# Pre-LN attention/FFN block: split loading of the first two sequences and a dedicated pipeline tail for the last sequence

A Trainium2 kernel in raw Bass, reviewed for correctness before it was run.

## The reference

~~~python
import numpy as np
import jax
import jax.numpy as jnp
def _softmax(x, axis=-1):
    return jax.nn.softmax(x, axis=axis)
def _gelu(x):
    return jax.nn.gelu(x, approximate=True)
def _silu(x):
    return jax.nn.silu(x)
def _sigmoid(x):
    return jax.nn.sigmoid(x)
def _layernorm(x, axis=-1, eps=1e-05):
    m = jnp.mean(x, axis=axis, keepdims=True)
    v = jnp.var(x, axis=axis, keepdims=True)
    return (x - m) / jnp.sqrt(v + eps)
def _scatter_add(tgt, idx, src, axis=0):
    return tgt.at[idx].add(src)
def _segment_sum(src, seg, n):
    return jax.ops.segment_sum(src, seg, n)
kernel_name = 'mk_seq_preln_d1_jaxref_r8_5135a7'
def setup_inputs(seed: int=0):
    np.random.seed(seed)
    _w = jnp.asarray
    def _L0_attn_setup():
        import math
        import jax, jax.numpy as jnp
        import numpy as np
        B, L, D_MODEL = (2, 256, 128)
        N_HEAD, HEAD_DIM = (16, 64)
        ATT_SCALE = 1.0
        key = jax.random.key(seed)
        ks = jax.random.split(key, 6)
        HD = N_HEAD * HEAD_DIM
        def xavier(k, fan_in, fan_out):
            lim = math.sqrt(6.0 / (fan_in + fan_out))
            return jax.random.uniform(k, (fan_in, fan_out), jnp.float32, -lim, lim)
        return {'x': jax.random.normal(ks[0], (B, L, D_MODEL), jnp.float32), 'Wq': xavier(ks[1], D_MODEL, HD), 'bq': jnp.zeros((HD,), jnp.float32), 'Wk': xavier(ks[2], D_MODEL, HD), 'bk': jnp.zeros((HD,), jnp.float32), 'Wv': xavier(ks[3], D_MODEL, HD), 'bv': jnp.zeros((HD,), jnp.float32), 'Wo': xavier(ks[4], HD, D_MODEL), 'bo': jax.random.uniform(ks[5], (D_MODEL,), jnp.float32, -1.0 / math.sqrt(HD), 1.0 / math.sqrt(HD))}
    _L0_attn_in = _L0_attn_setup()
    def _L0_ffn_setup():
        import jax, jax.numpy as jnp
        import numpy as np
        BLOCK = 16
        _GRID = jnp.array([0.0, 0.5, 1.0, 1.5, 2.0, 3.0, 4.0, 6.0], dtype=jnp.float32)
        _MID = jnp.array([0.25, 0.75, 1.25, 1.75, 2.5, 3.5, 5.0], dtype=jnp.float32)
        def fp4_quant_dequant(x):
            shape = x.shape
            xb = x.reshape(shape[:-1] + (shape[-1] // BLOCK, BLOCK))
            scale = jnp.max(jnp.abs(xb), axis=-1, keepdims=True) / 6.0
            scale = jnp.maximum(scale, jnp.float32(1e-12))
            xn = xb / scale
            idx = jnp.searchsorted(_MID, jnp.abs(xn))
            q = _GRID[idx] * jnp.sign(xn) * scale
            return q.reshape(shape)
        def fp4_linear(x, w):
            xq = fp4_quant_dequant(x)
            wq = fp4_quant_dequant(w)
            return jnp.einsum('bsk,nk->bsn', xq, wq)
        key = jax.random.key(seed)
        k1, k2, k3, k4 = jax.random.split(key, 4)
        H, I = (128, 352)
        x = jax.random.normal(k1, (4, 512, H), dtype=jnp.float32)
        w_gate = jax.random.normal(k2, (I, H), dtype=jnp.float32) * 0.02
        w_up = jax.random.normal(k3, (I, H), dtype=jnp.float32) * 0.02
        w_down = jax.random.normal(k4, (H, I), dtype=jnp.float32) * 0.02
        return {'x': x, 'w_gate': w_gate, 'w_up': w_up, 'w_down': w_down}
    _L0_ffn_in = _L0_ffn_setup()
    _d = {'L0_attn_x': _L0_attn_in['x'], 'L0_attn_Wq': _L0_attn_in['Wq'], 'L0_attn_bq': _L0_attn_in['bq'], 'L0_attn_Wk': _L0_attn_in['Wk'], 'L0_attn_bk': _L0_attn_in['bk'], 'L0_attn_Wv': _L0_attn_in['Wv'], 'L0_attn_bv': _L0_attn_in['bv'], 'L0_attn_Wo': _L0_attn_in['Wo'], 'L0_attn_bo': _L0_attn_in['bo'], 'L0_ffn_w_gate': _L0_ffn_in['w_gate'], 'L0_ffn_w_up': _L0_ffn_in['w_up'], 'L0_ffn_w_down': _L0_ffn_in['w_down']}
    _x0 = _d['L0_attn_x']
    _d['L0_attn_x'] = jax.random.normal(jax.random.fold_in(jax.random.key(seed), 1), (32, 256, 128), dtype=_x0.dtype)
    del _x0
    return _d
def reference(L0_attn_x, L0_attn_Wq, L0_attn_bq, L0_attn_Wk, L0_attn_bk, L0_attn_Wv, L0_attn_bv, L0_attn_Wo, L0_attn_bo, L0_ffn_w_gate, L0_ffn_w_up, L0_ffn_w_down):
    def _L0_attn_ref(x, Wq, bq, Wk, bk, Wv, bv, Wo, bo):
        import math
        import jax, jax.numpy as jnp
        import numpy as np
        B, L, D_MODEL = (2, 256, 128)
        N_HEAD, HEAD_DIM = (16, 64)
        ATT_SCALE = 1.0
        b, l, _ = x.shape
        q = (x @ Wq + bq).reshape(b, l, N_HEAD, HEAD_DIM)
        k = (x @ Wk + bk).reshape(b, l, N_HEAD, HEAD_DIM)
        v = (x @ Wv + bv).reshape(b, l, N_HEAD, HEAD_DIM)
        scale = 1.0 / math.sqrt(HEAD_DIM ** ATT_SCALE)
        scores = jnp.einsum('blhd,bmhd->bhlm', q, k) * scale
        attn = jnp.einsum('bhlm,bmhd->blhd', scores, v)
        out = attn.reshape(b, l, N_HEAD * HEAD_DIM) @ Wo + bo
        return out
    def _L0_ffn_ref(x, w_gate, w_up, w_down):
        import jax, jax.numpy as jnp
        import numpy as np
        BLOCK = 16
        _GRID = jnp.array([0.0, 0.5, 1.0, 1.5, 2.0, 3.0, 4.0, 6.0], dtype=jnp.float32)
        _MID = jnp.array([0.25, 0.75, 1.25, 1.75, 2.5, 3.5, 5.0], dtype=jnp.float32)
        def fp4_quant_dequant(x):
            shape = x.shape
            xb = x.reshape(shape[:-1] + (shape[-1] // BLOCK, BLOCK))
            scale = jnp.max(jnp.abs(xb), axis=-1, keepdims=True) / 6.0
            scale = jnp.maximum(scale, jnp.float32(1e-12))
            xn = xb / scale
            idx = jnp.searchsorted(_MID, jnp.abs(xn))
            q = _GRID[idx] * jnp.sign(xn) * scale
            return q.reshape(shape)
        def fp4_linear(x, w):
            xq = fp4_quant_dequant(x)
            wq = fp4_quant_dequant(w)
            return jnp.einsum('bsk,nk->bsn', xq, wq)
        gate = fp4_linear(x, w_gate)
        y = fp4_linear(x, w_up)
        h = jax.nn.silu(gate) * y
        return fp4_linear(h, w_down)
    x = L0_attn_x
    x = x + _L0_attn_ref(_layernorm(x, axis=-1), L0_attn_Wq, L0_attn_bq, L0_attn_Wk, L0_attn_bk, L0_attn_Wv, L0_attn_bv, L0_attn_Wo, L0_attn_bo)
    x = x + _L0_ffn_ref(_layernorm(x, axis=-1), L0_ffn_w_gate, L0_ffn_w_up, L0_ffn_w_down)
    return x
_drawn_inputs = setup_inputs
def setup_inputs(seed=0):
    import zlib
    import numpy as np
    out = dict(_drawn_inputs(seed))
    spreads = {'L0_attn_bq': (0.0, 0.1), 'L0_attn_bk': (0.0, 0.1), 'L0_attn_bv': (0.0, 0.1)}
    factors = {'L0_attn_bo': 8.0, 'L0_ffn_w_gate': 8.0, 'L0_ffn_w_up': 8.0, 'L0_ffn_w_down': 8.0}
    for name, (base, spread) in spreads.items():
        noise = np.random.default_rng([zlib.crc32(name.encode()), seed]).standard_normal(out[name].shape)
        drawn = base * np.exp(spread * noise) if base else spread * noise
        out[name] = jnp.asarray(drawn.astype(out[name].dtype))
    for name, factor in factors.items():
        out[name] = (out[name] * factor).astype(out[name].dtype)
    return out
~~~

## The kernel before

This version passed the check below.

~~~python
from contextlib import ExitStack
import numpy as np
import concourse.bass as bass
from concourse import mybir
P = 128
EPS = 1e-5
BLOCK = 16
MAXQ = 6.0
FLOOR = 1e-12
TIES_DOWN = 1.0 - 2.0**-22
C0 = float(341 * 2**14)
C2_ROOT = float(np.sqrt(2.0**22 / 6.0))
HEAD_DIM = 64
ALU = mybir.AluOpType
ACT = mybir.ActivationFunctionType
F32 = mybir.dt.float32
F32R = mybir.dt.float32r
BF16 = mybir.dt.bfloat16
AX_X = mybir.AxisListType.X
def preln_block(nc, x, Wq, bq, Wk, bk, Wv, bv, Wo, bo, w_gate, w_up, w_down, out):
    NB, L, D = x.shape
    HD = Wq.shape[1]
    F = w_gate.shape[0]
    T = L // P
    NP = HD // P
    H = HD // HEAD_DIM
    NC = H // 4
    assert D == P and T == 2 and F <= 3 * P and F % BLOCK == 0 and NB % 2 == 0
    XW = T * D
    HW = T * F
    TAIL = F - P
    GT = (F + P - 1) // P
    LAST = F - (GT - 1) * P
    DOWN = 2 * GT * P
    WN = DOWN + F
    SCALE = float(HEAD_DIM) ** -0.5
    DEPTH = 4
    x_v = x.rearrange("b (p t) d -> p b (t d)", t=T)
    out_v = out.rearrange("b (p t) d -> b p (t d)", t=T)
    with ExitStack() as ctx:
        def sb(name, shape, dt=F32):
            return ctx.enter_context(nc.sbuf_tensor(name, shape, dt))
        def ps(name):
            return ctx.enter_context(nc.psum_tensor(name, [P, 512], F32))
        def sem(name):
            return ctx.enter_context(nc.semaphore(name))
        ident = sb("ident", [P, P])
        wqkv_in = [sb(f"w{n}_in", [P, HD]) for n in "qkv"]
        bias_in = sb("bias_in", [3 * NP, P])
        bias_T = sb("bias_T", [P, 3 * NP])
        w_last = sb("w_last", [P, 3, NP])
        wkv_T = [sb(f"w{n}_T", [P, NP, P]) for n in "kv"]
        wq_T = sb("wq_T", [P, H, P])
        wo_in = sb("wo_in", [P, H, D])
        A_T = sb("A_T", [P, H, P])
        B_hi = sb("B_hi", [P, H * D], F32R)
        B_lo = sb("B_lo", [P, H * D], F32R)
        bo_row = sb("bo_row", [P, D])
        ffn_in = sb("ffn_in", [P, WN])
        ffn_y = sb("ffn_y", [P, WN])
        ffn_sq = sb("ffn_sq", [P, WN], BF16)
        ffn_u = sb("ffn_u", [P, WN])
        ffn_q = sb("ffn_q", [P, WN])
        ffn_tail = sb("ffn_tail", [P, P])
        ffn_sc = sb("ffn_sc", [P, 4, WN // BLOCK])
        w_hi = [sb(f"w{n}_hi", [P, F], F32R) for n in "gu"]
        w_lo = [sb(f"w{n}_lo", [P, F], F32R) for n in "gu"]
        wd_T = sb("wd_T", [P, 3, D])
        x_all = sb("x_all", [P, NB * XW])
        half = sb("half", [P, T])
        eps = sb("eps", [P, T])
        minus = sb("minus", [P, T])
        table_out = sb("table_out", [P, T])
        stat1 = sb("stat1", [P, T, 6])
        mv1 = sb("mv1", [P, T, 2])
        var1 = sb("var1", [P, T])
        rstd1 = sb("rstd1", [P, T])
        shift1 = sb("shift1", [P, 2, T])
        xa = [sb(f"xa{s}", [P, T, D]) for s in range(2)]
        xa_T = [sb(f"xa_T{s}", [P, XW]) for s in range(2)]
        G_hi = sb("G_hi", [P, D], F32R)
        G_lo = sb("G_lo", [P, D], F32R)
        GB = sb("GB", [P, NC, 512])
        M_sb = sb("M_sb", [P, D])
        stat2 = sb("stat2", [P, T, 6])
        mv2 = sb("mv2", [P, T, 2])
        var2 = sb("var2", [P, T])
        rstd2 = sb("rstd2", [P, T])
        shift2 = sb("shift2", [P, 2, T])
        xn = sb("xn", [P, XW])
        xsc = sb("xsc", [P, 4, XW // BLOCK])
        xy = sb("xy", [P, XW])
        xsq = sb("xsq", [P, XW], BF16)
        xu = sb("xu", [P, XW])
        xq = sb("xq", [P, XW])
        xz = sb("xz", [P, XW])
        xz_hi = sb("xz_hi", [P, XW], F32R)
        xz_lo = sb("xz_lo", [P, XW], F32R)
        silu = sb("silu", [P, T, F])
        h = sb("h", [P, HW])
        hsc = sb("hsc", [P, 4, HW // BLOCK])
        hy = sb("hy", [P, HW])
        hsq = sb("hsq", [P, HW], BF16)
        hu = sb("hu", [P, HW])
        hq = sb("hq", [P, HW])
        hz = sb("hz", [P, HW])
        hz_T = sb("hz_T", [P, T, 3 * P])
        ps_gb = [ps("ps_gb0"), ps("ps_gb1")]
        ps_x = ps("ps_x")
        ps_m = ps("ps_m")
        ps_gate = ps("ps_gate")
        ps_up = ps("ps_up")
        ps_h = [ps("ps_h0"), ps("ps_h1")]
        X_T, GRAM = slice(0, XW), slice(XW, XW + D)
        b_banks = ps_gb + ps_h
        M_, O_ = slice(0, D), slice(D, D + XW)
        s_win = [sem(f"w{n}_loaded") for n in "qkvo"]
        s_wffn, s_misc = sem("w_ffn_in"), sem("bias_in_s")
        s_x0, s_xrest, s_bo = sem("x_first_in"), sem("x_rest_in"), sem("bo_in")
        s_zero, s_eye0, s_eye = sem("zeroed"), sem("eye_zeroed"), sem("eye_ready")
        s_biasp, s_wtp, s_wlast, s_wtc, s_bT = sem("bias_T_psum"), sem("wT_psum"), sem("w_last_copied"), sem("wT_centred"), sem("bias_T_s")
        s_wpad, s_qbias = sem("head_blocks_zeroed"), sem("wT_bias_copied")
        s_abp, s_as, s_bhi, s_blo = sem("AB_psum"), sem("A_copied"), sem("B_hi_copied"), sem("B_lo_copied")
        s_fq, s_fsq, s_fz, s_ftp, s_fts = (sem("ffn_quant_step"), sem("ffn_sq_ready"), sem("ffn_z_ready"),
                                           sem("ffn_T_psum"), sem("ffn_T_copied"))
        s_wlo, s_table, s_ones, s_bo0, s_pad = sem("ffn_lo_ready"), sem("silu_table_loaded"), sem("ones_set"), sem("bo_zeroed"), sem("ffn_rows_zeroed")
        s_st1, s_mv1, s_var1, s_rs1, s_sh1, s_xa = (sem("stat1_ready"), sem("mv1_ready"), sem("var1_ready"),
                                                    sem("rstd1_ready"), sem("shift1_ready"), sem("xa_ready"))
        s_gram, s_ghi, s_glo, s_xaT = sem("gram_psum"), sem("G_hi_ready"), sem("G_lo_ready"), sem("xa_T_ready")
        s_gbp, s_gbs, s_mp, s_ms = sem("GB_psum"), sem("GB_ready"), sem("M_psum"), sem("M_ready")
        s_o, s_x1 = sem("O_psum"), sem("x1_ready")
        s_st2, s_mv2, s_var2, s_rs2, s_sh2, s_xn = (sem("stat2_ready"), sem("mv2_ready"), sem("var2_ready"),
                                                    sem("rstd2_ready"), sem("shift2_ready"), sem("xn_ready"))
        s_xq, s_xy, s_xsq, s_xz = sem("x_quant_step"), sem("xy_ready"), sem("xsq_ready"), sem("xz_ready")
        s_zTp, s_zhi, s_zlo = sem("xz_T_psum"), sem("xz_hi_ready"), sem("xz_lo_ready")
        s_gu, s_silu, s_h = sem("gate_up_psum"), sem("silu_ready"), sem("h_ready")
        s_hq, s_hy, s_hsq, s_hz = sem("h_quant_step"), sem("hy_ready"), sem("hsq_ready"), sem("hz_ready")
        s_hTp, s_hT, s_dn = sem("hz_T_psum"), sem("hz_T_ready"), sem("down_psum")
        s_out, s_stored = sem("out_ready"), sem("out_stored")
        def w_banks(n):
            return ps_h if n == 1 else ps_gb
        def after(eng, s, n, per=1, k=None):
            if isinstance(n, int) and n < 0:
                return
            eng.wait_ge(s, n * per + (per if k is None else k))
        def have(n):
            return not isinstance(n, int) or 0 <= n < NB
        def blocks(ap):
            return ap.rearrange("p (n b) -> p n b", b=BLOCK)
        def per_block(ap, width):
            return ap.unsqueeze(2).to_broadcast([P, width // BLOCK, BLOCK])
        def seq(b, at=0, width=XW):
            return x_all[:, bass.ds(b * XW + at, width)]
        def pipeline(eng, body):
            for i in range(DEPTH):
                body(i, i % 2)
            with eng.Fori(DEPTH, NB - 2, 2) as i:
                body(i, 0)
                body(i + 1, 1)
            for i in range(NB - 2, NB + DEPTH):
                body(i, i % 2)
        block = ctx.enter_context(nc.Block())
        @block.sync
        def _(sp):
            sp.dma_start(x_all[:, 0:2 * XW].rearrange("p (b w) -> p b w", w=XW), x_v[:, 0:2, :]).then_inc(s_x0, 16)
            for n, b in enumerate((bq, bk, bv)):
                sp.dma_start(bias_in[n * NP:(n + 1) * NP, :], b.rearrange("(c p) -> c p", p=P)).then_inc(s_misc, 16)
            for n, (w, W) in enumerate(zip(wqkv_in, (Wq, Wk, Wv))):
                sp.dma_start(w[:, :], W).then_inc(s_win[n], 16)
            for n, W in enumerate((w_gate, w_up)):
                full = (GT - 1) * P
                sp.dma_start(ffn_in[:, n * GT * P:n * GT * P + full].rearrange("p (c k) -> p c k", k=P),
                             W[0:full, :].rearrange("(c p) k -> p c k", p=P)).then_inc(s_wffn, 16)
                sp.dma_start(ffn_in[0:LAST, n * GT * P + full:(n + 1) * GT * P], W[full:F, :]).then_inc(s_wffn, 16)
            sp.dma_start(ffn_in[:, DOWN:WN], w_down).then_inc(s_wffn, 16)
            sp.wait_ge(s_wpad, 2)
            for r in range(2):
                rows = slice(r * HEAD_DIM, (r + 1) * HEAD_DIM)
                sp.dma_start(wo_in[rows, r:H:2, :],
                             Wo.rearrange("(c p) n -> p c n", p=P)[rows, :, :]).then_inc(s_win[3], 16)
            sp.dma_start(x_all[:, 2 * XW:].rearrange("p (b w) -> p b w", w=XW), x_v[:, 2:NB, :]).then_inc(s_xrest, 16)
            sp.wait_ge(s_bo0, 1)
            sp.dma_start(bo_row[P - 1:P, :], bo.rearrange("(a d) -> a d", a=1)).then_inc(s_bo, 16)
            def step(i, s):
                b = i - DEPTH
                if have(b):
                    after(sp, s_out, b)
                    sp.dma_start(out_v[b], seq(b)).then_inc(s_stored, 16)
            pipeline(sp, step)
            sp.wait_ge(s_stored, 16 * NB)
        @block.gpsimd
        def _(pool):
            for r in range(2):
                nc.gpsimd.memset(wo_in[(1 - r) * HEAD_DIM:(2 - r) * HEAD_DIM, r:H:2, :], 0.0).then_inc(s_wpad, 1)
                pool.wait_ge(s_wpad, r + 1)
            nc.gpsimd.memset(ident[:, :], 0.0).then_inc(s_eye0, 1)
            nc.gpsimd.memset(bo_row[:, :], 0.0).then_inc(s_bo0, 1)
            nc.gpsimd.memset(ffn_tail[:, 0:P - LAST], 0.0).then_inc(s_zero, 1)
            nc.gpsimd.memset(half[:, :], -0.5).then_inc(s_zero, 1)
            nc.gpsimd.memset(eps[:, :], EPS).then_inc(s_zero, 1)
            nc.gpsimd.memset(minus[:, :], -1.0).then_inc(s_zero, 1)
            for s in range(2):
                nc.gpsimd.memset(xa[s][:, :, D - 1:D], 1.0).then_inc(s_ones, 1)
            pool.wait_ge(s_eye0, 1)
            nc.gpsimd.affine_select(out=ident[:, :], in_=ident[:, :], compare_op=ALU.not_equal, fill=1.0, base=0,
                                    pattern=[[-1, P]], channel_multiplier=1).then_inc(s_eye, 1)
            pool.wait_ge(s_zero, 4)
            def rstd(b, mv, var, rs, shift, s_mv, s_var, s_rs, s_sh):
                after(pool, s_mv, b, T)
                nc.gpsimd.tensor_tensor(var[:, :], mv[:, :, 1], eps[:, :], ALU.add).then_inc(s_var, 1)
                nc.gpsimd.tensor_tensor(shift[:, 0, :], mv[:, :, 0], minus[:, :], ALU.mult).then_inc(s_var, 1)
                after(pool, s_var, b, 2)
                nc.gpsimd.tensor_tensor(rs[:, :], var[:, :], half[:, :], ALU.pow).then_inc(s_rs, 1)
                after(pool, s_rs, b)
                nc.gpsimd.tensor_tensor(shift[:, 1, :], shift[:, 0, :], rs[:, :], ALU.mult).then_inc(s_sh, 1)
            rstd(0, mv1, var1, rstd1, shift1, s_mv1, s_var1, s_rs1, s_sh1)
            def step(i, s):
                if have(i - 1):
                    rstd(i - 1, mv2, var2, rstd2, shift2, s_mv2, s_var2, s_rs2, s_sh2)
                if have(i + 1):
                    rstd(i + 1, mv1, var1, rstd1, shift1, s_mv1, s_var1, s_rs1, s_sh1)
            pipeline(pool, step)
        @block.scalar
        def _(act):
            def ln_apply_first():
                act.wait_ge(s_zero, 4)
                nc.scalar.activation(table_out[:, :], minus[:, :], ACT.Silu).then_inc(s_table, 1)
                act.wait_ge(s_ones, 2)
                after(act, s_sh1, 0)
                ln1_apply(0, 0)
            def ffn_square():
                act.wait_ge(s_fq, 4)
                nc.scalar.activation(ffn_sq[:, :], ffn_y[:, :], ACT.Square, scale=C2_ROOT).then_inc(s_fsq, 1)
            def weights():
                act.wait_ge(s_biasp, 1)
                nc.scalar.copy(bias_T[:, :], ps_x[:, 0:3 * NP]).then_inc(s_bT, 1)
                for g in range(NC):
                    if g == NC - 1:
                        ffn_square()
                    act.wait_ge(s_abp, g + 1)
                    nc.scalar.activation(A_T[:, 4 * g:4 * g + 4, :].rearrange("p a b -> p (a b)"),
                                         [ps_gate, ps_up][g % 2][:, :], ACT.Copy, scale=SCALE).then_inc(s_as, 1)
                gram_copies(0, 0)
                for g in range(NC):
                    act.wait_ge(s_abp, NC + g + 1)
                    nc.scalar.copy(B_hi[:, 512 * g:512 * g + 512], b_banks[g][:, :]).then_inc(s_bhi, 1)
            def ffn_copies():
                for n, bank in enumerate((ps_gate, ps_up)):
                    act.wait_ge(s_ftp, n + 1)
                    nc.scalar.copy(w_hi[n][:, :], bank[:, 0:F]).then_inc(s_fts, 1)
                act.wait_ge(s_ftp, 3)
                nc.scalar.copy(wd_T[:, :, :].rearrange("p a b -> p (a b)"), ps_h[0][:, 0:3 * P]).then_inc(s_fts, 1)
            def ln_apply(src, dst, rs, shift, s_done):
                for t in range(T):
                    nc.scalar.activation(dst(t), src(t), ACT.Identity, bias=shift[:, 1, t:t + 1],
                                         scale=rs[:, t:t + 1]).then_inc(s_done, 1)
            def ln1_apply(b, s):
                ln_apply(lambda t: seq(b, t * D, D - 1), lambda t: xa[s][:, t, 0:D - 1], rstd1, shift1, s_xa)
            def gb_copy(i, c):
                after(act, s_gbp, i, NC, c + 1)
                nc.scalar.copy(GB[:, c, :], ps_gb[c % 2][:, :]).then_inc(s_gbs, 1)
            def gram_copies(i, s):
                after(act, s_gram, i)
                nc.scalar.copy(G_hi[:, :], ps_x[:, GRAM]).then_inc(s_ghi, 1)
                nc.scalar.copy(xa_T[s][:, :], ps_x[:, X_T]).then_inc(s_xaT, 1)
            def silu_of(b, t):
                after(act, s_gu, b, 2 * T, 2 * t + 1)
                nc.scalar.activation(silu[:, t, :], ps_gate[:, 0:F], ACT.Silu).then_inc(s_silu, 1)
            def step(i, s):
                X, U, V = i - 1, i - 2, i - 3
                if have(i):
                    gb_copy(i, 0)
                if isinstance(i, int) and i == 1:
                    ffn_copies()
                if have(U):
                    after(act, s_zTp, U)
                    nc.scalar.copy(xz_hi[:, :], ps_x[:, X_T]).then_inc(s_zhi, 1)
                if have(V):
                    after(act, s_hy, V)
                    nc.scalar.activation(hsq[:, :], hy[:, :], ACT.Square, scale=C2_ROOT).then_inc(s_hsq, 1)
                if have(i):
                    gb_copy(i, 1)
                    gb_copy(i, 2)
                if have(X):
                    after(act, s_sh2, X)
                if have(U):
                    silu_of(U, 0)
                if have(X):
                    ln_apply(lambda t: seq(X, t * D, D), lambda t: xn[:, t * D:(t + 1) * D], rstd2, shift2, s_xn)
                if have(i):
                    gb_copy(i, 3)
                if have(i + 1):
                    after(act, s_sh1, i + 1)
                if have(U):
                    silu_of(U, 1)
                if have(i + 1):
                    ln1_apply(i + 1, 1 - s)
                if have(X):
                    after(act, s_xy, X)
                    nc.scalar.activation(xsq[:, :], xy[:, :], ACT.Square, scale=C2_ROOT).then_inc(s_xsq, 1)
                if have(V):
                    for t in range(T):
                        after(act, s_hTp, V, T, t + 1)
                        nc.scalar.copy(hz_T[:, t, :], ps_h[t][:, 0:3 * P]).then_inc(s_hT, 1)
                if have(i + 1):
                    gram_copies(i + 1, 1 - s)
            ln_apply_first()
            weights()
            pipeline(act, step)
        @block.vector
        def _(dve):
            def ln_stats(b, stat, s_st):
                for t in range(T):
                    nc.vector.bn_stats(stat[:, t, :], seq(b, t * D, D)).then_inc(s_st, 1)
            def ln_aggr(stat, mv, s_mv):
                for t in range(T):
                    nc.vector.bn_aggr(mv[:, t, :], stat[:, t, :]).then_inc(s_mv, 1)
            def q_max(sc, src, s_q):
                nc.vector.tensor_reduce(sc[:, 0, :], blocks(src), AX_X, ALU.max,
                                        apply_absolute_value=True).then_inc(s_q, 1)
            def q_scale(sc, s_q, b):
                after(dve, s_q, b, 5, 1)
                nc.vector.tensor_scalar(sc[:, 1, :], sc[:, 0, :], 1.0 / MAXQ, FLOOR, ALU.mult, ALU.max).then_inc(s_q, 1)
            def q_recip(sc, s_q, b):
                after(dve, s_q, b, 5, 2)
                nc.vector.reciprocal(sc[:, 2, :], sc[:, 1, :]).then_inc(s_q, 1)
            def q_div(sc, src, y, width, s_q, s_y, b):
                after(dve, s_q, b, 5, 3)
                nc.vector.scalar_tensor_tensor(out=blocks(y), in0=blocks(src), scalar=TIES_DOWN,
                                               in1=per_block(sc[:, 2, :], width), op0=ALU.mult,
                                               op1=ALU.mult).then_inc(s_y, 1)
            def q_u(sq, y, u, s_q):
                nc.vector.scalar_tensor_tensor(out=u, in0=sq, scalar=C0, in1=y, op0=ALU.add,
                                               op1=ALU.subtract).then_inc(s_q, 1)
            def q_q(sq, u, q, s_q, b):
                after(dve, s_q, b, 5, 4)
                nc.vector.scalar_tensor_tensor(out=q, in0=sq, scalar=C0, in1=u, op0=ALU.add,
                                               op1=ALU.subtract).then_inc(s_q, 1)
            def q_z(sc, q, z, width, s_q, s_z, b):
                after(dve, s_q, b, 5, 5)
                nc.vector.tensor_tensor(blocks(z), blocks(q), per_block(sc[:, 1, :], width), ALU.mult).then_inc(s_z, 1)
            def ffn_quantise_1():
                dve.wait_ge(s_zero, 4)
                dve.wait_ge(s_wffn, 80)
                dve.wait_ge(s_pad, 4)
                q_max(ffn_sc, ffn_in[:, :], s_fq)
                q_scale(ffn_sc, s_fq, 0)
                q_recip(ffn_sc, s_fq, 0)
                dve.wait_ge(s_fq, 3)
                nc.vector.scalar_tensor_tensor(out=blocks(ffn_y[:, :]), in0=blocks(ffn_in[:, :]), scalar=TIES_DOWN,
                                               in1=per_block(ffn_sc[:, 2, :], WN), op0=ALU.mult,
                                               op1=ALU.mult).then_inc(s_fq, 1)
            def ffn_quantise_2():
                dve.wait_ge(s_fsq, 1)
                nc.vector.scalar_tensor_tensor(out=ffn_u[:, :], in0=ffn_sq[:, :], scalar=C0, in1=ffn_y[:, :],
                                               op0=ALU.add, op1=ALU.subtract).then_inc(s_fq, 1)
            def ffn_quantise_3():
                dve.wait_ge(s_fq, 5)
                nc.vector.scalar_tensor_tensor(out=ffn_q[:, :], in0=ffn_sq[:, :], scalar=C0, in1=ffn_u[:, :],
                                               op0=ALU.add, op1=ALU.subtract).then_inc(s_fq, 1)
                dve.wait_ge(s_fq, 6)
                nc.vector.tensor_tensor(blocks(ffn_y[:, :]), blocks(ffn_q[:, :]), per_block(ffn_sc[:, 1, :], WN),
                                        ALU.mult).then_inc(s_fz, 1)
                dve.wait_ge(s_fz, 1)
                nc.vector.tensor_copy(ffn_tail[:, P - LAST:P], ffn_y[:, DOWN + (GT - 1) * P:WN]).then_inc(s_fz, 1)
            def ffn_low_parts():
                for n, bank in enumerate((ps_gate, ps_up)):
                    dve.wait_ge(s_fts, n + 1)
                    nc.vector.tensor_tensor(w_lo[n][:, :], bank[:, 0:F], w_hi[n][:, :].bitcast(F32),
                                            ALU.subtract).then_inc(s_wlo, 1)
            def gram_low_part(i):
                after(dve, s_xaT, i)
                nc.vector.tensor_tensor(G_lo[:, :], ps_x[:, GRAM], G_hi[:, :].bitcast(F32),
                                        ALU.subtract).then_inc(s_glo, 1)
            def h_product(b, t):
                after(dve, s_silu, b, T, t + 1)
                after(dve, s_gu, b, 2 * T, 2 * t + 2)
                nc.vector.tensor_tensor(h[:, t * F:(t + 1) * F], ps_up[:, 0:F], silu[:, t, :],
                                        ALU.mult).then_inc(s_h, 1)
            def projection_biases():
                dve.wait_ge(s_bT, 1)
                for r in range(2):
                    rows = slice(r * HEAD_DIM, (r + 1) * HEAD_DIM)
                    nc.vector.tensor_copy(wq_T[rows, r:H:2, P - 1], bias_T[rows, 0:NP]).then_inc(s_qbias, 1)
                for n in (1, 2):
                    nc.vector.tensor_copy(wkv_T[n - 1][:, :, P - 1],
                                          bias_T[:, n * NP:(n + 1) * NP]).then_inc(s_qbias, 1)
            nc.vector.memset(ffn_in[LAST:P, (GT - 1) * P:GT * P], 0.0).then_inc(s_pad, 1)
            nc.vector.memset(ffn_in[LAST:P, (2 * GT - 1) * P:2 * GT * P], 0.0).then_inc(s_pad, 1)
            dve.wait_ge(s_x0, 16)
            ln_stats(0, stat1, s_st1)
            after(dve, s_st1, 0, T)
            ln_aggr(stat1, mv1, s_mv1)
            nc.vector.memset(wq_T[0:HEAD_DIM, 1:H:2, :], 0.0).then_inc(s_pad, 1)
            nc.vector.memset(wq_T[HEAD_DIM:P, 0:H:2, :], 0.0).then_inc(s_pad, 1)
            HN = NP // 2
            for n in range(3):
                for c in range(2):
                    pairs = slice(c * HN, (c + 1) * HN)
                    bank = w_banks(n)[c][:, :].rearrange("p (a b) -> p a b", b=P)
                    dve.wait_ge(s_wtp, 2 * n + c + 1)
                    nc.vector.tensor_copy(w_last[:, n, pairs], bank[:, :, P - 1]).then_inc(s_wlast, 1)
                    dve.wait_ge(s_wlast, 2 * n + c + 1)
                    for r in range(2):
                        rows = slice(r * HEAD_DIM, (r + 1) * HEAD_DIM) if n == 0 else slice(0, P)
                        dst = wq_T[rows, 2 * c * HN + r:2 * (c + 1) * HN:2, :] if n == 0 else wkv_T[n - 1][:, pairs, :]
                        if n == 0 or r == 1:
                            nc.vector.tensor_tensor(dst[:, :, 0:P - 1], bank[rows, :, 0:P - 1],
                                                    w_last[rows, n, pairs].unsqueeze(2).to_broadcast(
                                                        [rows.stop - rows.start, HN, P - 1]),
                                                    ALU.subtract).then_inc(s_wtc, 1)
                if n == 0:
                    projection_biases()
                if n == 1:
                    ffn_quantise_1()
            ffn_quantise_2()
            gram_low_part(0)
            for g in range(NC):
                dve.wait_ge(s_bhi, g + 1)
                nc.vector.tensor_tensor(B_lo[:, 512 * g:512 * g + 512], b_banks[g][:, :],
                                        B_hi[:, 512 * g:512 * g + 512].bitcast(F32), ALU.subtract).then_inc(s_blo, 1)
            dve.wait_ge(s_bo, 16)
            def step(i, s):
                X, U, V, W = i - 1, i - 2, i - 3, i - 4
                if isinstance(i, int) and i == 1:
                    dve.wait_ge(s_xrest, 16)
                if have(X):
                    ln_stats(X, stat2, s_st2)
                    after(dve, s_st2, X, T)
                if have(W):
                    after(dve, s_dn, W)
                    nc.vector.tensor_tensor(seq(W), ps_h[0][:, 0:XW], seq(W), ALU.add).then_inc(s_out, 1)
                if have(X):
                    ln_aggr(stat2, mv2, s_mv2)
                if have(U):
                    after(dve, s_zhi, U)
                    nc.vector.tensor_tensor(xz_lo[:, :], ps_x[:, X_T], xz_hi[:, :].bitcast(F32),
                                            ALU.subtract).then_inc(s_zlo, 1)
                if have(i + 1):
                    ln_stats(i + 1, stat1, s_st1)
                    after(dve, s_st1, i + 1, T)
                if have(V):
                    after(dve, s_hsq, V)
                    q_u(hsq[:, :], hy[:, :], hu[:, :], s_hq)
                if have(i + 1):
                    ln_aggr(stat1, mv1, s_mv1)
                if isinstance(i, int) and i < 2:
                    (ffn_quantise_3, ffn_low_parts)[i]()
                if have(V):
                    q_q(hsq[:, :], hu[:, :], hq[:, :], s_hq, V)
                if have(U):
                    h_product(U, 0)
                if have(V):
                    q_z(hsc, hq[:, :], hz[:, :], HW, s_hq, s_hz, V)
                if have(X):
                    after(dve, s_xn, X, T)
                    q_max(xsc, xn[:, :], s_xq)
                    q_scale(xsc, s_xq, X)
                    q_recip(xsc, s_xq, X)
                if have(U):
                    h_product(U, 1)
                if have(X):
                    q_div(xsc, xn[:, :], xy[:, :], XW, s_xq, s_xy, X)
                if have(U):
                    after(dve, s_h, U, T)
                    q_max(hsc, h[:, :], s_hq)
                if have(X):
                    after(dve, s_xsq, X)
                    q_u(xsq[:, :], xy[:, :], xu[:, :], s_xq)
                if have(U):
                    q_scale(hsc, s_hq, U)
                if have(i):
                    after(dve, s_mp, i)
                    nc.vector.tensor_tensor(M_sb[:, :], ps_m[:, M_], bo_row[:, :], ALU.add).then_inc(s_ms, 1)
                if have(X):
                    q_q(xsq[:, :], xu[:, :], xq[:, :], s_xq, X)
                if have(U):
                    q_recip(hsc, s_hq, U)
                if have(X):
                    q_z(xsc, xq[:, :], xz[:, :], XW, s_xq, s_xz, X)
                if have(i + 1):
                    gram_low_part(i + 1)
                if have(i):
                    after(dve, s_o, i)
                    nc.vector.tensor_tensor(seq(i), ps_m[:, O_], seq(i), ALU.add).then_inc(s_x1, 1)
                    after(dve, s_x1, i)
                if have(U):
                    q_div(hsc, h[:, :], hy[:, :], HW, s_hq, s_hy, U)
            pipeline(dve, step)
        @block.tensor
        def _(pe):
            def projection_transposes(n, c):
                pe.wait_ge(s_win[n], 16)
                if n == 2:
                    pe.wait_ge(s_wtc, 2 * c + 2)
                for k in range(4):
                    j = 4 * c + k
                    last = nc.tensor.transpose(w_banks(n)[c][:, k * P:(k + 1) * P], wqkv_in[n][:, j * P:(j + 1) * P],
                                               ident[:, :])
                last.then_inc(s_wtp, 1)
            def head_products(g, bank, lhs, rhs):
                for k in range(2):
                    j = 2 * g + k
                    last = nc.tensor.matmul(bank[:, 2 * k * P:2 * (k + 1) * P], lhs[:, j, :],
                                            rhs[:, 2 * j:2 * j + 2, :].rearrange("p a b -> p (a b)"), start=True,
                                            stop=True)
                last.then_inc(s_abp, 1)
            def a_products(g):
                if g >= 2:
                    pe.wait_ge(s_as, g - 1)
                head_products(g, [ps_gate, ps_up][g % 2], wkv_T[0], wq_T)
            def ffn_transposes():
                pe.wait_ge(s_fz, 2)
                for n, bank in enumerate((ps_gate, ps_up)):
                    for k in range(GT):
                        at = (n * GT + k) * P
                        last = nc.tensor.transpose(bank[:, k * P:(k + 1) * P], ffn_y[:, at:at + P], ident[:, :])
                    last.then_inc(s_ftp, 1)
                for k in range(3):
                    src = ffn_y[:, DOWN + k * P:DOWN + (k + 1) * P] if k < 2 else ffn_tail[:, :]
                    last = nc.tensor.transpose(ps_h[0][:, k * P:(k + 1) * P], src, ident[:, :])
                last.then_inc(s_ftp, 1)
            def gram(i, s):
                after(pe, s_xa, i, T)
                after(pe, s_zlo, i - 3)
                for t in range(T):
                    nc.tensor.transpose(ps_x[:, t * P:(t + 1) * P], xa[s][:, t, :], ident[:, :])
                for t in range(T):
                    last = nc.tensor.matmul(ps_x[:, GRAM], xa[s][:, t, :], xa[s][:, t, :], start=(t == 0),
                                            stop=(t == T - 1))
                last.then_inc(s_gram, 1)
            pe.wait_ge(s_eye, 1)
            for c in range(2):
                projection_transposes(0, c)
            pe.wait_ge(s_misc, 48)
            nc.tensor.transpose(ps_x[:, 0:3 * NP], bias_in[:, :], ident[0:3 * NP, 0:3 * NP]).then_inc(s_biasp, 1)
            for c in range(2):
                projection_transposes(1, c)
            pe.wait_ge(s_qbias, 4)
            pe.wait_ge(s_pad, 4)
            pe.wait_ge(s_wtc, 5)
            a_products(0)
            a_products(1)
            projection_transposes(2, 0)
            pe.wait_ge(s_wtc, 6)
            a_products(2)
            projection_transposes(2, 1)
            a_products(3)
            pe.wait_ge(s_bT, 1)
            gram(0, 0)
            pe.wait_ge(s_win[3], 32)
            pe.wait_ge(s_wtc, 8)
            for g in range(NC):
                head_products(g, b_banks[g], wkv_T[1], wo_in)
            def attn_out(b, s):
                after(pe, s_ms, b)
                for t in range(T):
                    last = nc.tensor.matmul(ps_m[:, D + t * D:D + (t + 1) * D], xa_T[s][:, t * P:(t + 1) * P],
                                            M_sb[:, :], start=True, stop=True)
                last.then_inc(s_o, 1)
            def gb(i, c):
                if c == 0:
                    after(pe, s_ghi, i)
                if c < 2:
                    after(pe, s_gbs, i - 1, NC, c + 3)
                else:
                    after(pe, s_gbs, i, NC, c - 1)
                if isinstance(i, int) and i == 0:
                    pe.wait_ge(s_blo, c + 1)
                cols = slice(512 * c, 512 * c + 512)
                nc.tensor.matmul(ps_gb[c % 2][:, :], G_hi[:, :], B_hi[:, cols], start=True, stop=False)
                nc.tensor.matmul(ps_gb[c % 2][:, :], G_hi[:, :], B_lo[:, cols], start=False, stop=False)
                if c == 0:
                    after(pe, s_glo, i)
                nc.tensor.matmul(ps_gb[c % 2][:, :], G_lo[:, :], B_hi[:, cols], start=False,
                                 stop=True).then_inc(s_gbp, 1)
            def m_sum(i, c):
                if c == 0:
                    after(pe, s_x1, i - 1)
                after(pe, s_gbs, i, NC, c + 1)
                for k in range(4):
                    first, last = c == 0 and k == 0, c == NC - 1 and k == 3
                    mm = nc.tensor.matmul(ps_m[:, M_], A_T[:, 4 * c + k, :], GB[:, c, k * D:(k + 1) * D], start=first,
                                          stop=last)
                if last:
                    mm.then_inc(s_mp, 1)
            def z_transposes(b):
                after(pe, s_xz, b)
                after(pe, s_glo, b + 2 if not isinstance(b, int) else min(b + 2, NB - 1))
                for t in range(T):
                    last = nc.tensor.transpose(ps_x[:, t * P:(t + 1) * P], xz[:, t * P:(t + 1) * P], ident[:, :])
                last.then_inc(s_zTp, 1)
            def gate_up(b, t):
                after(pe, s_h, b if t else b - 1, T, 1 if t else T)
                z = slice(t * P, (t + 1) * P)
                if t == 0:
                    after(pe, s_zhi, b)
                for n, bank in enumerate((ps_gate, ps_up)):
                    nc.tensor.matmul(bank[:, 0:F], xz_hi[:, z], w_hi[n][:, :], start=True, stop=False)
                    nc.tensor.matmul(bank[:, 0:F], xz_hi[:, z], w_lo[n][:, :], start=False, stop=False)
                    if t == 0 and n == 0:
                        after(pe, s_zlo, b)
                    nc.tensor.matmul(bank[:, 0:F], xz_lo[:, z], w_hi[n][:, :], start=False,
                                     stop=True).then_inc(s_gu, 1)
            def h_transposes(b):
                after(pe, s_hz, b)
                after(pe, s_out, b - 1)
                for t in range(T):
                    for k, at in enumerate((0, P, F - P)):
                        last = nc.tensor.transpose(ps_h[t][:, k * P:(k + 1) * P], hz[:, t * F + at:t * F + at + P],
                                                   ident[:, :])
                    last.then_inc(s_hTp, 1)
            def down(b):
                after(pe, s_hT, b, T)
                for t in range(T):
                    for k in range(3):
                        last = nc.tensor.matmul(ps_h[0][:, t * D:(t + 1) * D], hz_T[:, t, k * P:(k + 1) * P],
                                                wd_T[:, k, :], start=(k == 0), stop=(k == 2))
                last.then_inc(s_dn, 1)
            def step(i, s):
                X, U, V = i - 1, i - 2, i - 3
                if have(i):
                    gb(i, 0)
                if isinstance(i, int) and i == 1:
                    ffn_transposes()
                if isinstance(i, int) and i == 2:
                    pe.wait_ge(s_fts, 3)
                    pe.wait_ge(s_wlo, 2)
                if have(U):
                    z_transposes(U)
                if have(i):
                    gb(i, 1)
                    m_sum(i, 0)
                    gb(i, 2)
                if have(U):
                    gate_up(U, 0)
                if have(i):
                    m_sum(i, 1)
                    gb(i, 3)
                if have(U):
                    gate_up(U, 1)
                if have(i):
                    m_sum(i, 2)
                if have(V):
                    h_transposes(V)
                if have(i):
                    m_sum(i, 3)
                if have(i + 1):
                    gram(i + 1, 1 - s)
                if have(i):
                    attn_out(i, s)
                if have(V):
                    down(V)
            pipeline(pe, step)
_INS = ["L0_attn_x", "L0_attn_Wq", "L0_attn_bq", "L0_attn_Wk", "L0_attn_bk", "L0_attn_Wv", "L0_attn_bv", "L0_attn_Wo",
        "L0_attn_bo", "L0_ffn_w_gate", "L0_ffn_w_up", "L0_ffn_w_down"]
def kernel(**inputs):
    import concourse.bacc as bacc
    from concourse.bass_utils import run_bass_kernel_spmd
    nc = bacc.Bacc("TRN2", target_bir_lowering=False, num_devices=1)
    arrays, args = {}, []
    for name in _INS:
        a = np.ascontiguousarray(inputs[name])
        arrays[f"in_{name}_dram"] = a
        args.append(nc.dram_tensor(f"in_{name}_dram", a.shape, mybir.dt.from_np(a.dtype), kind="ExternalInput").ap())
    shape = inputs["L0_attn_x"].shape
    args.append(nc.dram_tensor("out_0_dram", shape, F32, kind="ExternalOutput").ap())
    preln_block(nc, *args)
    r = run_bass_kernel_spmd(nc, [arrays], core_ids=[0])
    return r.results[0]["out_0_dram"]
~~~

## The change

The change shortens both ends of the software pipeline. At the head, sequences 0 and 1 are loaded by separate DMAs, so the first LayerNorm starts after one sequence and the Wq, Wk and Wv loads go ahead of the second. At the tail, the three nearly empty steps are replaced by a `drain()` on the scalar, vector and tensor engines and by explicit last stores on the sync engine. It handles the last sequence in two token halves and uses PSUM banks that are idle by then (`ps_gb` for the second gate/up pair and the transposes, `ps_gate`/`ps_up` for the down product), so quantisation, transposes, the down product and the store overlap.

~~~diff
--- before.py
+++ after.py
@@ -115,9 +115,9 @@
         b_banks = ps_gb + ps_h
         M_, O_ = slice(0, D), slice(D, D + XW)
         s_win = [sem(f"w{n}_loaded") for n in "qkvo"]
         s_wffn, s_misc = sem("w_ffn_in"), sem("bias_in_s")
-        s_x0, s_xrest, s_bo = sem("x_first_in"), sem("x_rest_in"), sem("bo_in")
+        s_x0, s_x1in, s_xrest, s_bo = sem("x_first_in"), sem("x_second_in"), sem("x_rest_in"), sem("bo_in")
         s_zero, s_eye0, s_eye = sem("zeroed"), sem("eye_zeroed"), sem("eye_ready")
         s_biasp, s_wtp, s_wlast, s_wtc, s_bT = sem("bias_T_psum"), sem("wT_psum"), sem("w_last_copied"), sem("wT_centred"), sem("bias_T_s")
         s_wpad, s_qbias = sem("head_blocks_zeroed"), sem("wT_bias_copied")
         s_abp, s_as, s_bhi, s_blo = sem("AB_psum"), sem("A_copied"), sem("B_hi_copied"), sem("B_lo_copied")
@@ -150,24 +150,29 @@
         def per_block(ap, width):
             return ap.unsqueeze(2).to_broadcast([P, width // BLOCK, BLOCK])
         def seq(b, at=0, width=XW):
             return x_all[:, bass.ds(b * XW + at, width)]
+        END = NB - 1
+        gu_banks = [(ps_gate, ps_up), (ps_gb[0], ps_gb[1])]
+        def banks(b, t):
+            return gu_banks[t if isinstance(b, int) and b == END else 0]
         def pipeline(eng, body):
             for i in range(DEPTH):
                 body(i, i % 2)
             with eng.Fori(DEPTH, NB - 2, 2) as i:
                 body(i, 0)
                 body(i + 1, 1)
-            for i in range(NB - 2, NB + DEPTH):
+            for i in range(NB - 2, NB + 1):
                 body(i, i % 2)
         block = ctx.enter_context(nc.Block())
         @block.sync
         def _(sp):
-            sp.dma_start(x_all[:, 0:2 * XW].rearrange("p (b w) -> p b w", w=XW), x_v[:, 0:2, :]).then_inc(s_x0, 16)
+            sp.dma_start(seq(0), x_v[:, 0, :]).then_inc(s_x0, 16)
             for n, b in enumerate((bq, bk, bv)):
                 sp.dma_start(bias_in[n * NP:(n + 1) * NP, :], b.rearrange("(c p) -> c p", p=P)).then_inc(s_misc, 16)
             for n, (w, W) in enumerate(zip(wqkv_in, (Wq, Wk, Wv))):
                 sp.dma_start(w[:, :], W).then_inc(s_win[n], 16)
+            sp.dma_start(seq(1), x_v[:, 1, :]).then_inc(s_x1in, 16)
             for n, W in enumerate((w_gate, w_up)):
                 full = (GT - 1) * P
                 sp.dma_start(ffn_in[:, n * GT * P:n * GT * P + full].rearrange("p (c k) -> p c k", k=P),
                              W[0:full, :].rearrange("(c p) k -> p c k", p=P)).then_inc(s_wffn, 16)
@@ -186,9 +191,15 @@
                 if have(b):
                     after(sp, s_out, b)
                     sp.dma_start(out_v[b], seq(b)).then_inc(s_stored, 16)
             pipeline(sp, step)
-            sp.wait_ge(s_stored, 16 * NB)
+            for b in (END - 2, END - 1):
+                after(sp, s_out, b)
+                sp.dma_start(out_v[b], seq(b)).then_inc(s_stored, 16)
+            for t in range(T):
+                sp.wait_ge(s_out, END + t + 1)
+                sp.dma_start(out_v[END][:, t * D:(t + 1) * D], seq(END, t * D, D)).then_inc(s_stored, 16)
+            sp.wait_ge(s_stored, 16 * (END + T))
         @block.gpsimd
         def _(pool):
             for r in range(2):
                 nc.gpsimd.memset(wo_in[(1 - r) * HEAD_DIM:(2 - r) * HEAD_DIM, r:H:2, :], 0.0).then_inc(s_wpad, 1)
@@ -262,23 +273,42 @@
             def gram_copies(i, s):
                 after(act, s_gram, i)
                 nc.scalar.copy(G_hi[:, :], ps_x[:, GRAM]).then_inc(s_ghi, 1)
                 nc.scalar.copy(xa_T[s][:, :], ps_x[:, X_T]).then_inc(s_xaT, 1)
+            def xz_high_part(b):
+                after(act, s_zTp, b)
+                nc.scalar.copy(xz_hi[:, :], ps_x[:, X_T]).then_inc(s_zhi, 1)
+            def h_square(b):
+                after(act, s_hy, b)
+                nc.scalar.activation(hsq[:, :], hy[:, :], ACT.Square, scale=C2_ROOT).then_inc(s_hsq, 1)
+            def hT_copies(b, from_banks):
+                for t in range(T):
+                    after(act, s_hTp, b, T, t + 1)
+                    nc.scalar.copy(hz_T[:, t, :], from_banks[t][:, 0:3 * P]).then_inc(s_hT, 1)
+            def drain():
+                xz_high_part(END)
+                h_square(END - 1)
+                silu_of(END, 0)
+                silu_of(END, 1)
+                hT_copies(END - 1, ps_h)
+                for t in range(T):
+                    act.wait_ge(s_hy, END + t + 1)
+                    half = slice(t * F, (t + 1) * F)
+                    nc.scalar.activation(hsq[:, half], hy[:, half], ACT.Square, scale=C2_ROOT).then_inc(s_hsq, 1)
+                hT_copies(END, ps_gb)
             def silu_of(b, t):
                 after(act, s_gu, b, 2 * T, 2 * t + 1)
-                nc.scalar.activation(silu[:, t, :], ps_gate[:, 0:F], ACT.Silu).then_inc(s_silu, 1)
+                nc.scalar.activation(silu[:, t, :], banks(b, t)[0][:, 0:F], ACT.Silu).then_inc(s_silu, 1)
             def step(i, s):
                 X, U, V = i - 1, i - 2, i - 3
                 if have(i):
                     gb_copy(i, 0)
                 if isinstance(i, int) and i == 1:
                     ffn_copies()
                 if have(U):
-                    after(act, s_zTp, U)
-                    nc.scalar.copy(xz_hi[:, :], ps_x[:, X_T]).then_inc(s_zhi, 1)
+                    xz_high_part(U)
                 if have(V):
-                    after(act, s_hy, V)
-                    nc.scalar.activation(hsq[:, :], hy[:, :], ACT.Square, scale=C2_ROOT).then_inc(s_hsq, 1)
+                    h_square(V)
                 if have(i):
                     gb_copy(i, 1)
                     gb_copy(i, 2)
                 if have(X):
@@ -298,16 +328,15 @@
                 if have(X):
                     after(act, s_xy, X)
                     nc.scalar.activation(xsq[:, :], xy[:, :], ACT.Square, scale=C2_ROOT).then_inc(s_xsq, 1)
                 if have(V):
-                    for t in range(T):
-                        after(act, s_hTp, V, T, t + 1)
-                        nc.scalar.copy(hz_T[:, t, :], ps_h[t][:, 0:3 * P]).then_inc(s_hT, 1)
+                    hT_copies(V, ps_h)
                 if have(i + 1):
                     gram_copies(i + 1, 1 - s)
             ln_apply_first()
             weights()
             pipeline(act, step)
+            drain()
         @block.vector
         def _(dve):
             def ln_stats(b, stat, s_st):
                 for t in range(T):
@@ -374,9 +403,9 @@
                                         ALU.subtract).then_inc(s_glo, 1)
             def h_product(b, t):
                 after(dve, s_silu, b, T, t + 1)
                 after(dve, s_gu, b, 2 * T, 2 * t + 2)
-                nc.vector.tensor_tensor(h[:, t * F:(t + 1) * F], ps_up[:, 0:F], silu[:, t, :],
+                nc.vector.tensor_tensor(h[:, t * F:(t + 1) * F], banks(b, t)[1][:, 0:F], silu[:, t, :],
                                         ALU.mult).then_inc(s_h, 1)
             def projection_biases():
                 dve.wait_ge(s_bT, 1)
                 for r in range(2):
@@ -419,24 +448,70 @@
                 dve.wait_ge(s_bhi, g + 1)
                 nc.vector.tensor_tensor(B_lo[:, 512 * g:512 * g + 512], b_banks[g][:, :],
                                         B_hi[:, 512 * g:512 * g + 512].bitcast(F32), ALU.subtract).then_inc(s_blo, 1)
             dve.wait_ge(s_bo, 16)
+            def xz_low_part(b):
+                after(dve, s_zhi, b)
+                nc.vector.tensor_tensor(xz_lo[:, :], ps_x[:, X_T], xz_hi[:, :].bitcast(F32),
+                                        ALU.subtract).then_inc(s_zlo, 1)
+            def output(b):
+                after(dve, s_dn, b)
+                nc.vector.tensor_tensor(seq(b), ps_h[0][:, 0:XW], seq(b), ALU.add).then_inc(s_out, 1)
+            def drain():
+                output(END - 2)
+                xz_low_part(END)
+                after(dve, s_hsq, END - 1)
+                q_u(hsq[:, :], hy[:, :], hu[:, :], s_hq)
+                q_q(hsq[:, :], hu[:, :], hq[:, :], s_hq, END - 1)
+                h_product(END, 0)
+                q_z(hsc, hq[:, :], hz[:, :], HW, s_hq, s_hz, END - 1)
+                h_product(END, 1)
+                done = 5 * END
+                halves = [(slice(t * F, (t + 1) * F), hsc[:, :, t * F // BLOCK:(t + 1) * F // BLOCK]) for t in range(T)]
+                for t, (half, sc) in enumerate(halves):
+                    after(dve, s_h, END, T, t + 1)
+                    q_max(sc, h[:, half], s_hq)
+                for t, (half, sc) in enumerate(halves):
+                    dve.wait_ge(s_hq, done + t + 1)
+                    nc.vector.tensor_scalar(sc[:, 1, :], sc[:, 0, :], 1.0 / MAXQ, FLOOR, ALU.mult,
+                                            ALU.max).then_inc(s_hq, 1)
+                for t, (half, sc) in enumerate(halves):
+                    dve.wait_ge(s_hq, done + T + t + 1)
+                    nc.vector.reciprocal(sc[:, 2, :], sc[:, 1, :]).then_inc(s_hq, 1)
+                for t, (half, sc) in enumerate(halves):
+                    dve.wait_ge(s_hq, done + 2 * T + t + 1)
+                    nc.vector.scalar_tensor_tensor(out=blocks(hy[:, half]), in0=blocks(h[:, half]), scalar=TIES_DOWN,
+                                                   in1=per_block(sc[:, 2, :], F), op0=ALU.mult,
+                                                   op1=ALU.mult).then_inc(s_hy, 1)
+                output(END - 1)
+                for t, (half, sc) in enumerate(halves):
+                    dve.wait_ge(s_hsq, END + t + 1)
+                    q_u(hsq[:, half], hy[:, half], hu[:, half], s_hq)
+                for t, (half, sc) in enumerate(halves):
+                    dve.wait_ge(s_hq, done + 3 * T + t + 1)
+                    nc.vector.scalar_tensor_tensor(out=hq[:, half], in0=hsq[:, half], scalar=C0, in1=hu[:, half],
+                                                   op0=ALU.add, op1=ALU.subtract).then_inc(s_hq, 1)
+                for t, (half, sc) in enumerate(halves):
+                    dve.wait_ge(s_hq, done + 4 * T + t + 1)
+                    nc.vector.tensor_tensor(blocks(hz[:, half]), blocks(hq[:, half]), per_block(sc[:, 1, :], F),
+                                            ALU.mult).then_inc(s_hz, 1)
+                for t in range(T):
+                    dve.wait_ge(s_dn, END + t + 1)
+                    x_half = seq(END, t * D, D)
+                    nc.vector.tensor_tensor(x_half, [ps_gate, ps_up][t][:, 0:D], x_half, ALU.add).then_inc(s_out, 1)
             def step(i, s):
                 X, U, V, W = i - 1, i - 2, i - 3, i - 4
-                if isinstance(i, int) and i == 1:
-                    dve.wait_ge(s_xrest, 16)
+                if isinstance(i, int) and i < 2:
+                    dve.wait_ge((s_x1in, s_xrest)[i], 16)
                 if have(X):
                     ln_stats(X, stat2, s_st2)
                     after(dve, s_st2, X, T)
                 if have(W):
-                    after(dve, s_dn, W)
-                    nc.vector.tensor_tensor(seq(W), ps_h[0][:, 0:XW], seq(W), ALU.add).then_inc(s_out, 1)
+                    output(W)
                 if have(X):
                     ln_aggr(stat2, mv2, s_mv2)
                 if have(U):
-                    after(dve, s_zhi, U)
-                    nc.vector.tensor_tensor(xz_lo[:, :], ps_x[:, X_T], xz_hi[:, :].bitcast(F32),
-                                            ALU.subtract).then_inc(s_zlo, 1)
+                    xz_low_part(U)
                 if have(i + 1):
                     ln_stats(i + 1, stat1, s_st1)
                     after(dve, s_st1, i + 1, T)
                 if have(V):
@@ -486,8 +561,9 @@
                     after(dve, s_x1, i)
                 if have(U):
                     q_div(hsc, h[:, :], hy[:, :], HW, s_hq, s_hy, U)
             pipeline(dve, step)
+            drain()
         @block.tensor
         def _(pe):
             def projection_transposes(n, c):
                 pe.wait_ge(s_win[n], 16)
@@ -590,13 +666,16 @@
                 for t in range(T):
                     last = nc.tensor.transpose(ps_x[:, t * P:(t + 1) * P], xz[:, t * P:(t + 1) * P], ident[:, :])
                 last.then_inc(s_zTp, 1)
             def gate_up(b, t):
-                after(pe, s_h, b if t else b - 1, T, 1 if t else T)
+                if t and isinstance(b, int) and b == END:
+                    after(pe, s_gbs, END, NC)
+                else:
+                    after(pe, s_h, b if t else b - 1, T, 1 if t else T)
                 z = slice(t * P, (t + 1) * P)
                 if t == 0:
                     after(pe, s_zhi, b)
-                for n, bank in enumerate((ps_gate, ps_up)):
+                for n, bank in enumerate(banks(b, t)):
                     nc.tensor.matmul(bank[:, 0:F], xz_hi[:, z], w_hi[n][:, :], start=True, stop=False)
                     nc.tensor.matmul(bank[:, 0:F], xz_hi[:, z], w_lo[n][:, :], start=False, stop=False)
                     if t == 0 and n == 0:
                         after(pe, s_zlo, b)
@@ -616,8 +695,26 @@
                     for k in range(3):
                         last = nc.tensor.matmul(ps_h[0][:, t * D:(t + 1) * D], hz_T[:, t, k * P:(k + 1) * P],
                                                 wd_T[:, k, :], start=(k == 0), stop=(k == 2))
                 last.then_inc(s_dn, 1)
+            def drain():
+                z_transposes(END)
+                gate_up(END, 0)
+                gate_up(END, 1)
+                h_transposes(END - 1)
+                down(END - 1)
+                for t in range(T):
+                    pe.wait_ge(s_hz, END + t + 1)
+                    for k, at in enumerate((0, P, F - P)):
+                        last = nc.tensor.transpose(ps_gb[t][:, k * P:(k + 1) * P], hz[:, t * F + at:t * F + at + P],
+                                                   ident[:, :])
+                    last.then_inc(s_hTp, 1)
+                for t in range(T):
+                    after(pe, s_hT, END, T, t + 1)
+                    for k in range(3):
+                        last = nc.tensor.matmul([ps_gate, ps_up][t][:, 0:D], hz_T[:, t, k * P:(k + 1) * P],
+                                                wd_T[:, k, :], start=(k == 0), stop=(k == 2))
+                    last.then_inc(s_dn, 1)
             def step(i, s):
                 X, U, V = i - 1, i - 2, i - 3
                 if have(i):
                     gb(i, 0)
@@ -651,8 +748,9 @@
                     attn_out(i, s)
                 if have(V):
                     down(V)
             pipeline(pe, step)
+            drain()
 _INS = ["L0_attn_x", "L0_attn_Wq", "L0_attn_bq", "L0_attn_Wk", "L0_attn_bk", "L0_attn_Wv", "L0_attn_bv", "L0_attn_Wo",
         "L0_attn_bo", "L0_ffn_w_gate", "L0_ffn_w_up", "L0_ffn_w_down"]
 def kernel(**inputs):
     import concourse.bacc as bacc
~~~

## The check

The check is the build for the chip, then a run in the instruction-level simulator with its race detector on. The run must end, and the outputs must be finite and agree with the reference within bounds. The ways it can end:

A. it passes
B. a data race: two accesses to the same memory (SBUF, PSUM or DRAM) that nothing orders, a PSUM bank conflict among them
C. a semaphore race: a wait that different increments can meet, or an increment or clear that is not ordered with a wait and can change what the wait sees
D. deadlock or hang: instructions wait on each other for ever, whether the build finds the cycle, the simulator stops, or the run times out
E. NaN or inf turns up in an output or on the way
F. wrong values: finite, but they differ from the reference by more than the check allows
G. a read of memory that was never written or still holds another tile's data, or an access out of bounds
H. the build refuses the kernel: no space, an operand or instruction that the hardware rules do not allow, or a check of the builder such as low-precision accumulation
I. the chip stops the program with an error

## The review, before the run

Sizes: NB=32, T=2, D=128, F=352, HW=704, END=31.

**Coverage of the steps.** `pipeline` now runs 0–3, the loop over 4–29, then 30, 31, 32. Step 32 has X=31, U=30, V=29, W=28. What remains is output 29, gate/up and h for 31, the h quantisation and down product for 30, and the same for 31. The drains do exactly these, in the old order on DVE and ACT. GpSimd's last `rstd(31, mv2…)` falls in step 32, so it needs no drain.

**s_hq.** It counts five per sequence. In the drain, `q_u` for 30 makes it 154, and `q_q` waits for 154 and makes it 155 = `done`.
- The two maxima give 156 and 157; the scales wait for 156 and 157 and give 158 and 159.
- The reciprocals wait for 158 and 159 and give 160 and 161; the divisions wait for 160 and 161.
- `q_u` gives 162 and 163, `hq` waits for those and gives 164 and 165, and `hz` waits for 164 and 165.

All increments come from DVE in order.

**Other counts.**
- `s_hy`, `s_hsq`, `s_hz`, `s_dn` and `s_out` each stand at 31 after sequence 30. The halves make 32 and 33, which match the `END + t + 1` waits.
- `s_hTp` and `s_hT` stand at 62; the waits are 63 and 64.
- `s_stored` ends at 16·33, which is `16 * (END + T)`.

**PSUM reuse, the place that deserves the least trust.**
- `gate_up(END, 1)` writes `ps_gb` after `after(pe, s_gbs, END, NC)`, which is 128. That is ACT's last GB copy, so the banks are free.
- `xz_hi` and `xz_lo` were already waited for in the t=0 call on the same engine.
- `silu[:, 1]` is rewritten only after `s_gu` 127. PE issued that after `s_h` 62, so `h_product(30, 1)` has read the old value.
- The END transposes overwrite `ps_gb[0]` and `ps_gb[1]` after `s_hz` 32 and 33. Before those, DVE waited for `s_h` 64, and `h_product(END, 1)` waited for `s_silu` 64. So both the ACT read of `ps_gb[0]` and the DVE read of `ps_gb[1]` are finished.
- The END down product writes `ps_gate`/`ps_up`. Their last readers, `silu_of(END, 0)` and `h_product(END, 0)`, are finished by the same chain.
- DVE reads `ps_gate` while PE fills `ps_up`, and ACT reads `ps_gb[0]` while PE fills `ps_gb[1]`. These are different banks. The Trainium skill's "PSUM — Partial Sum Buffer" page makes sharing a bank and quadrant the hazard, and that does not occur here.
- `ps_h[0]` for 30 is read by `output(END - 1)` and nothing writes it later.

**SBUF reuse.**
- `hz` for END is written after `output(END - 1)` waits for `s_dn` 31, so PE's transposes of 30 are over.
- `hz_T` is rewritten after `s_hTp` 63, which PE raises after `down(30)` in program order, as before.
- `hsq` is rewritten after `s_hy` 32, which comes after `q_q(30)`.
- `hy` is rewritten after DVE waited for ACT's square of 30.
- `hsc` halves are columns 0–21 and 22–43, and 352/16 = 22 keeps whole blocks in each half.
- The store of half 0 reads columns disjoint from those DVE is adding into.

**Deadlock.** ACT's `hT_copies(30)` needs PE's transposes, which need `q_z(30)`. That needs `h_product(END, 0)` and so `silu_of(END, 0)`, which ACT issues earlier. `output(END - 1)` needs `down(30)`, which needs only those copies. No cycle appears.

**Head.** DVE waits for `s_x0` before `ln_stats(0)`. At step 0 it waits for `s_x1in` before `ln_stats(1)`, and at step 1 for `s_xrest`. ACT's direct reads of `x_all` follow through `s_sh1`.

**Build and Python.** The local name `half` shadows the constant tensor only inside two drains that do not use that tensor. `banks` picks the alternate pair only for the Python integer 31. One extra semaphore is far from the limit. Shapes agree: `seq(0)` and `x_v[:, 0, :]` are [128, 256], and the half stores are [128, 128].

**Numerics.** Each block of 16 gets the same operations, so values do not change.

**Residual doubt.** The last two stores interleave 512-byte rows in DRAM with nothing ordering them. Their bytes are disjoint, so only a coarse range comparison would object.

Chances: A 0.91, B 0.03, C 0.01, D 0.015, E 0.005, F 0.01, G 0.005, H 0.01, I 0.005.

Forecast: A

## The result

The version passed the check.

## Which parts matter

Each of these was run through the same check:

- the change without its part at lines 165 to 190 (from `sp.dma_start(x_all[:, 0:2 * XW].rearrange("p (b w) -> p b w", w=XW), x`) of the kernel before: deadlocked ("DeadlockException: Deadlock detected! / simulate(): machine quiescent with 59 timeline(s) still parked — deadlock: /   core 0 I-141: parked on SemWait { wait: SyncWait { sync_type: semaphore, id: 135, ant_name: Some("mv1_ready"), wait_mode: sem_ge_imm, wait_value: Some(4), wait_reg: None }, receive_overhead_ns: 35 }")

## Why

The only run with a part left out concerns the first and last lines of the sync engine. It drops lines 165 to 190, which hold both the split load and the new stores at the end. The old first DMA then loads both sequences and raises only `s_x0`, so nothing ever raises `s_x1in`.

In code order, the vector engine opens step 0 with `dve.wait_ge((s_x1in, s_xrest)[i], 16)`, ahead of `ln_stats(1)` and `ln_aggr(stat1, mv1, s_mv1)`. In GpSimd's step 0, `rstd(1, …)` begins with `after(pool, s_mv, b, T)`, which is 1·2+2 = 4. GpSimd waits for the vector engine, and the vector engine waits for an increment that does not exist. The message names exactly `mv1_ready` with wait value 4. With the part in place, `sp.dma_start(seq(1), x_v[:, 1, :]).then_inc(s_x1in, 16)` supplies the 16.

That variant would also have ended on `sp.wait_ge(s_stored, 16 * NB)` with stores issued only up to sequence 28, which is 29 of 32. The run stalled at the head first, so this second shortage is a count from the code, not run.

The rest is settled by the pass and by tracing. Here END is 31.

**gate_up on borrowed banks.** `gate_up(END, 1)` writes `ps_gb`. Its guard `after(pe, s_gbs, END, NC)` waits for 31·4+4 = 128, the last GB copy of the last sequence. PE has already waited for the same 128 in `m_sum(END, 3)` during step 31, so by the code this guard repeats an order that PE already has.

**silu rewritten.** `silu_of(END, 1)` waits for `s_gu` 127. PE raises it only after `gate_up(END, 0)` has waited for `s_h` 62, the second product of sequence 30. So the old `silu[:, 1, :]` has been read.

**Transposes into `ps_gb`.** They wait for `s_hz` 32 and 33. On the vector engine these increments follow `h_product(END, 1)`, which itself waited for `s_silu` 64, and the vector engine's wait for `s_h` 64. Both the ACT and the vector reads of the pair are over.

**hz reused.** The END halves overwrite `hz` after `output(END - 1)` has waited for `s_dn` 31. PE raises that after the transposes of sequence 30. A second path gives the same order: ACT's `hT_copies(END - 1, ps_h)` waits for `s_hTp` 62 before the half squares that raise `s_hsq` 32 and 33, and the vector engine waits for those before it computes the new `hz`.

**Down product.** It writes `ps_gate` and `ps_up`, whose last readers, `silu_of(END, 0)` and `h_product(END, 0)`, are finished before `s_hz` 32. Each half has its own bank, so the vector engine can read one while PE fills the other.

**Counts.** After sequence 30, `s_hq` stands at 5·31 = 155 = `done`. Ten increments by halves follow, and each wait names the increment its own half needs. `s_hy`, `s_hsq`, `s_hz`, `s_dn` and `s_out` go from 31 to 33, and `s_hTp` and `s_hT` from 62 to 64. `s_stored` reaches 16·33 = `16 * (END + T)`.

**Numbers.** A half is 352 columns, 22 whole blocks of 16, so every block keeps its own scale and goes through the same operations.

The evidence does not test the tail separately: no run removes a drain or one of its waits.

## On a chip

The pass does not show that the shorter ends save time on a chip. The half stores write runs of 128 floats, 512 bytes, exactly the size below which the Trainium skill's "DMA: Bandwidth & Descriptors" page says the DMA engines read, modify and write; how two such neighbouring stores behave in flight together was not run on a chip.

## The review in hindsight

The forecast was right. The deciding steps were the count of `s_hq` from 155 to 165 against the waits built on `done`, and the tracing of each reader of `ps_gb`, `ps_gate` and `ps_up` before its bank is written again.

The head got the thinnest treatment. The review says "At step 0 it waits for `s_x1in` before `ln_stats(1)`" but does not name the one DMA that raises that semaphore. The run with the sync part left out shows that this pairing is essential: without it, by the code, no compute engine gets past step 0. The review found the right ordering there, yet did not point out how much rests on one increment.

The residual doubt about the two interleaved stores did not come true; the race detector raised no objection.

## What to carry to other kernels

When one load is split in two and a new semaphore covers the second half, check that the load and the wait for it arrive together; a wait with no increment stops every engine downstream, and the engine named in the message may be one step removed from it. When a pipeline's last trips are rewritten in finer pieces, recompute every cumulative count from the value the regular trips leave. For each PSUM bank borrowed by the tail, find its last reader and the wait that follows it.
